# A change to a kernel

A Trainium2 kernel in raw Bass. Each change is traced through the code before it is run; then its result is given, and at the end why.

## The inputs

The reference program's inputs, by name, type and shape:

~~~text
x: float32 [6144, 128]
adj: int32 [6144, 6144]
L0_gnn_input: float32 [6144, 128]
L0_gnn_weight: float32 [128, 128]
L1_gnn_attn: float32 [256, 1]
L2_gnn_W: float32 [128, 128]
L2_gnn_a: float32 [256, 1]
L3_gnn_Ws: float32 [128, 128]
L3_gnn_a: float32 [256, 1]
~~~

## The kernel

This version passes the check below. Parts that the changes do not touch are left out, as marked.

~~~python
import concourse.bass as bass
from concourse import mybir
from contextlib import ExitStack
F32, I32, U32, BF16 = mybir.dt.float32, mybir.dt.int32, mybir.dt.uint32, mybir.dt.bfloat16
ALU, ACT, AX = mybir.AluOpType, mybir.ActivationFunctionType, mybir.AxisListType
P = 128
N = 6144
D = 128
T = N // P
BANK = 512
CH = N // BANK
TPC = BANK // P
LAYERS = 4
SLOPE = 0.2
EPS = 1e-5
PENALTY = [-1e30, -1e9, -9e15, -9e15]
SCALE = [1.0 / 0.07, 1.0, 1.0, 1.0]
def general_path(nc, r, adj_d, x_d, inp_d, out_d):
    X, H, HT, VAL, COL, ADJ, PEN = r.region
    E, QT, PT = HT, H, PEN
    x3 = lambda b: b[:, :].rearrange("p (t d) -> p t d", d=D)
    adj_v = adj_d.rearrange("(p t) j -> p t j", t=T)
    row_major = lambda d: d.rearrange("(p t) d -> p t d", t=T)
    g = r.general
    def values(L):
        return x3(H) if L == 1 else x3(VAL)
    def sp(eng):
        eng.dma_start(x3(X), row_major(x_d)).then_inc(g["x_loaded"], 16)
        eng.dma_start(x3(VAL), row_major(inp_d)).then_inc(g["x_loaded"], 16)
        for L in range(LAYERS):
            with eng.Fori(0, T) as t:
                eng.wait_ge(g["penalty_ready"], t + (L * T + 1))
                eng.dma_start(ADJ[:, :].rearrange("p (o j) -> p o j", o=1).bitcast(I32),
                              adj_v[:, bass.ds(t, 1), :]).then_inc(g["adj_loaded"], 16)
        eng.wait_ge(g["row_done"], LAYERS * T)
        eng.dma_start(row_major(out_d), x3(X)).then_inc(g["stored"], 16)
        eng.wait_ge(g["stored"], 16)
    def vector(eng):
        n = [0]
        def link(ins):
            n[0] += 1
            ins.then_inc(g["vector_step"], 1)
            eng.wait_ge(g["vector_step"], n[0])
        nc.vector.memset(r.scrap[:], 0.0).then_inc(g["penalty_ready"], 1)
        eng.wait_ge(g["x_loaded"], 32)
        evac = 0
        for L in range(LAYERS):
# ... lines 48 to 52 left out
            link(nc.vector.tensor_tensor(h, x3(X), r.mean[:].unsqueeze(2).to_broadcast((P, T, D)), ALU.subtract))
            link(nc.vector.tensor_tensor(x3(PEN), h, h, ALU.mult))
            nc.vector.reduce_sum(r.var[:], x3(PEN), AX.X).then_inc(g["var_ready"], 1)
            eng.wait_ge(g["std_ready"], L + 1)
            link(nc.vector.reciprocal(r.rstd[:], r.std[:]))
            nc.vector.scalar_tensor_tensor(out=h, in0=h, scalar=0.0, in1=r.rstd[:].unsqueeze(2).to_broadcast((P, T, D)),
                                           op0=ALU.max, op1=ALU.mult).then_inc(g["h_ready"], 1)
            for c in range(CH):
                eng.wait_ge(g["psum_filled"], evac + 1)
                nc.vector.tensor_copy(HT[:, c * BANK:(c + 1) * BANK], r.ps[c % 4][:, :]).then_inc(g["psum_emptied"], 1)
                evac += 1
            if L == 0:
                for dst in (QT, COL):
                    for c in range(CH):
                        eng.wait_ge(g["psum_filled"], evac + 1)
                        nc.vector.tensor_copy(dst[:, c * BANK:(c + 1) * BANK], r.ps[c % 4][:, :]).then_inc(g["psum_emptied"], 1)
                        evac += 1
            else:
                for t in range(T):
                    eng.wait_ge(g["psum_filled"], evac + 1)
# ... lines 73 to 81 left out
            if L:
                eng.wait_ge(g["psum_emptied"], evac)
            per = 6 if L else 4
            base = n[0]
            with eng.Fori(0, T) as t:
                k = [0]
                def step(ins):
                    k[0] += 1
                    ins.then_inc(g["vector_step"], 1)
                    eng.wait_ge(g["vector_step"], t * per + (base + k[0]))
                eng.wait_ge(g["adj_loaded"], t * 16 + 16 * (L * T + 1))
                nc.vector.tensor_scalar(PEN[:, :], ADJ[:, :].bitcast(I32), 0.0, PENALTY[L], ALU.is_le, ALU.mult).then_inc(g["penalty_ready"], 1)
                if L == 0:
                    nc.vector.tensor_copy(r.query[:], QT[:, bass.ds(t * P, P)]).then_inc(g["query_ready"], 1)
                eng.wait_ge(g["penalty_ready"], t + (L * T + 2))
                if L:
                    step(nc.vector.tensor_scalar(E[:, :], COL[:, :], r.score[:, bass.ds(t, 1), 0], None, ALU.add))
                    step(nc.vector.scalar_tensor_tensor(out=E[:, :], in0=E[:, :], scalar=SLOPE, in1=E[:, :], op0=ALU.mult, op1=ALU.max))
                else:
                    eng.wait_ge(g["scores_ready"], t * CH + CH)
                step(nc.vector.tensor_tensor(E[:, :].rearrange("i (t p) -> i t p", t=T), E[:, :].rearrange("i (t p) -> i t p", t=T),
                                             PEN[:, :].rearrange("i (p t) -> i t p", t=T), ALU.add))
                step(nc.vector.reduce_max(r.rowmax[:], E[:, :], AX.X))
                nc.vector.tensor_scalar(E[:, :], E[:, :], r.rowmax[:, 0:1], SCALE[L], ALU.subtract, ALU.mult).then_inc(g["masked"], 1)
                eng.wait_ge(g["aggregated"], t + (L * T + 1))
                step(nc.vector.reciprocal(r.rz[:], r.z[:]))
                step(nc.vector.tensor_scalar(r.agg[:], r.ps[4][:, 0:D], r.rz[:, 0:1], None, ALU.mult))
                xt = x3(X)[:, bass.ds(t, 1), :]
                nc.vector.tensor_tensor(xt, xt, r.agg[:].rearrange("p (o d) -> p o d", o=1), ALU.add).then_inc(g["row_done"], 1)
                assert k[0] == per
            n[0] = base + T * per
    def scalar(eng):
        eng.wait_ge(r.eps_ready, 1)
        for L in range(LAYERS):
            eng.wait_ge(g["var_ready"], L + 1)
            nc.scalar.activation(r.std[:], r.var[:], ACT.Sqrt, bias=r.eps[:, 0:1], scale=1.0 / D).then_inc(g["std_ready"], 1)
            with eng.Fori(0, T) as t:
                if L == 0:
# ... lines 120 to 127 left out
    def tensor(eng):
        eng.wait_ge(r.weights_ready, r.WEIGHTS_READY)
        filled = 0
        def fill(bank_free):
            if bank_free > 4:
                eng.wait_ge(g["psum_emptied"], bank_free - 4)
        for L in range(LAYERS):
# ... lines 135 to 145 left out
            if L == 0:
# ... lines 147 to 150 left out
                for c in range(CH):
# ... lines 152 to 155 left out
                    filled += 1
            else:
                for t in range(T):
                    fill(filled + 1)
                    lo = D if L == 1 else 0
                    nc.tensor.matmul(r.ps[t % 4][:, lo:D + 2], HT[:, t * P:(t + 1) * P], r.wext[L][:, lo:D + 2], start=True, stop=True).then_inc(g["psum_filled"], 1)
                    filled += 1
# ... lines 163 to 167 left out
            with eng.Fori(0, T) as t:
# ... lines 169 to 185 left out
                last.then_inc(g["aggregated"], 1)
    return sp, vector, scalar, tensor
ARENA = 7 * N + 840
SEG = 3
SW = N // SEG
FOUND = 8
SLOTS = 12
SLOT_TILES = [43, 30, 17, 8, 4, 2] + [1] * (SLOTS - 6)
ZERO_T = 40
ZT = T - ZERO_T
ZERO_ROWS = 960
SKIP = ZT * P - ZERO_ROWS
CLASSES = 8
REC = 272
REC_Q, REC_NB, REC_ID = D, 2 * D, 2 * D + SLOTS
ROW = D + 2
ROW0 = D + 1
CHUNKS = [(0, 1, 12), (1, 1, 6), (2, 2, 5), (4, 4, 4), (8, 5, 3), (13, 4, 3), (17, 7, 2), (24, 6, 2), (30, 5, 1), (35, 5, 1), (40, 4, 1), (44, 4, 0)]
NC = len(CHUNKS)
RING = 3
CAP = 20
GROUP = 3
def chunk_tiles(c):
    t0, n, k = CHUNKS[c]
    return [t for t in range(t0, t0 + n) if t < SLOT_TILES[0]]
def chunk_groups(c):
    t0, n, k = CHUNKS[c]
    return [list(range(t, min(t + GROUP, t0 + n))) for t in range(t0, t0 + n, GROUP)]
ORDER = [[8, 9, 7, 10, 11, 6, 5, 4, 3, 2, 1, 0], [8, 9, 7, 6, 5, 4, 3, 2, 1, 0, 10, 11]] + 2 * [[8, 9, 7, 10, 11, 6, 5, 4, 3, 2, 1, 0]]
PARTS = [(30, 35), (35, 40), (24, 30), (40, 48), (0, 24)]
NG = sum(len(chunk_groups(c)) for c in range(NC))
TURN = [[sum(CHUNKS[c][2] > 0 for c in ORDER[L][:n]) + L * (NC - 1) for n in range(NC)] for L in range(LAYERS)]
GATHERS = [len(chunk_tiles(c)) * CHUNKS[c][2] for c in range(NC)]
DENSE_FIRST = 2
def stage_order(s):
    return ORDER[s - 1]
def groups_before(s, n):
    return sum(len(chunk_groups(c)) for c in stage_order(s)[:n])
DENSE = [list(range(n * T // (NC - 2), (n + 1) * T // (NC - 2))) for n in range(NC - 2)] + 2 * [[]]
def fast_path(nc, r, adj_d, x_d, inp_d, out_d, rec_d, tab_d):
    f = r.fast
    A = r.arena
    at = [0]
    def take(start, size):
        assert start + size <= ARENA, (start, size)
        return A[:, start:start + size]
    adjb = [take(i * N, N).bitcast(I32) for i in range(3)]
    mask_w = SEG * (SW + FOUND) // 2
# ... lines 234 to 238 left out
    recp = take(0, T * REC).rearrange("p (t c) -> p t c", t=T)
    xp = recp[:, :, 0:D]
    o = T * REC
    v_even1 = take(o, T * (ROW + 1)).rearrange("p (t c) -> p t c", t=T)
# ... lines 243 to 251 left out
    o += 2 * GROUP * D
    prod = take(o, CAP * D)
    assert o + CAP * D <= o_inp
    ZW = ZT * P
    DB = 4
    s_row, m_row, *db = [take(o_inp + i * ZW, ZW) for i in range(DB + 2)]
    vals = [None, v_odd, v_even, v_odd]
    row_major = lambda d: d.rearrange("(p t) d -> p t d", t=T)
    adj_v = adj_d.rearrange("(p t) j -> p t j", t=T)
    def dense_out(t):
        q = t - ZERO_T
        return r.ps[4 + q // 3][:, q % 3 * (D + 1):(q % 3 + 1) * (D + 1)]
    def sp(eng):
        eng.dma_start(rec[:, :, 0:D], row_major(x_d)).then_inc(f["x_loaded"], 16)
# ... lines 266 to 281 left out
        for s in (1, 2, 3):
            for i, c in enumerate(stage_order(s)):
                t0, n, k = CHUNKS[c]
                eng.wait_ge(f["projected_copied"], (s - 1) * NG + groups_before(s, i + 1))
                eng.dma_start(row_major(tab_d[s])[:, t0:t0 + n, :], vals[s][:, t0:t0 + n, :]).then_inc(f["table_written"], 16)
    def gpsimd(eng):
        nc.gpsimd.iota(r.own_id[:], pattern=[[1, T]], base=0, channel_multiplier=T).then_inc(f["id_ready"], 1)
        eng.memset(r.tri[:], 1.0).then_inc(f["pool_step"], 1)
        eng.wait_ge(f["pool_step"], 1)
        eng.affine_select(out=r.tri[:], in_=r.tri[:], compare_op=ALU.is_gt, fill=0.0, base=0,
                          pattern=[[1, P]], channel_multiplier=-1).then_inc(f["tri_ready"], 1)
        eng.wait_ge(f["place_ready"], 1)
        for t in range(T):
            nc.gpsimd.indirect_dma_start(out=rec_d[:, :], out_offset=bass.IndirectOffsetOnAxis(ap=r.place[:, t:t + 1], axis=0),
                                         in_=rec[:, t, :], in_offset=None).then_inc(f["rec_scattered"], 16)
        for L in range(LAYERS):
            if L == 0:
                eng.wait_ge(f["index_ready"], 1)
                eng.wait_ge(f["table0_written"], 16)
            else:
                eng.wait_ge(f["places_ready"], NC - 1)
                eng.wait_ge(f["table_written"], 16 * NC * L)
            width = ROW if L else ROW0
            index = r.index if L else r.index0
            for n, c in enumerate(ORDER[L]):
                k = CHUNKS[c][2]
                g = TURN[L][n]
                if L == 0 and n:
                    eng.wait_ge(f["index_ready"], 1 + [lo <= CHUNKS[c][0] < hi for lo, hi in PARTS].index(True))
                if k and g >= RING:
                    eng.wait_ge(f["rows_used"], g - RING + 1)
                for i, t in enumerate(chunk_tiles(c)):
                    for s in range(k):
                        w = (i * k + s) * width
                        nc.gpsimd.indirect_dma_start(out=gat[g % RING][:, w:w + width], out_offset=None, in_=tab_d[L][:, :],
                                                     in_offset=bass.IndirectOffsetOnAxis(ap=index[:, t, s:s + 1], axis=0)
                                                     ).then_inc(f["gathered%d" % (g % RING)], 16)
                if L == LAYERS - 1 and n >= 2:
                    store(eng, n - 2)
        for n in (NC - 2, NC - 1):
            store(eng, n)
        eng.wait_ge(f["stored"], 16 * T)
    def store(eng, n):
        eng.wait_ge(f["chunk_done"], (LAYERS - 1) * NC + n + 1)
        c = ORDER[LAYERS - 1][n]
        for t in range(CHUNKS[c][0], CHUNKS[c][0] + CHUNKS[c][1]):
            nc.gpsimd.indirect_dma_start(out=out_d[:, :], out_offset=bass.IndirectOffsetOnAxis(ap=r.own_p[:, t:t + 1], axis=0),
                                         in_=xp[:, t, :], in_offset=None).then_inc(f["stored"], 16)
    def vector(eng):
        n = [0]
        def link(ins):
            n[0] += 1
            ins.then_inc(f["vector_step"], 1)
            eng.wait_ge(f["vector_step"], n[0])
        V = nc.vector
        V.memset(r.minus_half[:], -0.5)
# ... lines 338 to 353 left out
        eng.wait_ge(f["x_std_ready"], 1)
        link(V.reciprocal(r.rstd[:], r.std[:]))
        V.scalar_tensor_tensor(out=r.shift[:], in0=r.mv[:, :, 0], scalar=-1.0, in1=r.rstd[:], op0=ALU.mult, op1=ALU.mult).then_inc(f["x_norm_ready"], 1)
        eng.wait_ge(f["id_ready"], 1)
        V.tensor_copy(rec[:, :, REC_ID], r.own_id[:])
        V.memset(rec[:, :, REC_ID + 1:REC], 0.0)
        V.memset(r.cum[:, 0:1], 0.0)
        with eng.Fori(0, T // 2) as i:
            eng.sem_clear(f["search_step"])
            k = [0]
            def step(ins):
                k[0] += 1
                ins.then_inc(f["search_step"], 1)
                return k[0]
            for b in range(2):
                for s in range(SEG):
# ... lines 370 to 374 left out
            V.memset(r.scrap[:], 0.0)
            done = step(V.tensor_tensor(r.number[:], r.found[:], r.seg_base[:], ALU.add))
            eng.wait_ge(f["search_step"], done)
            done = step(V.scalar_tensor_tensor(out=r.number[:], in0=r.found[:], scalar=float(SW), in1=r.number[:], op0=ALU.is_lt, op1=ALU.mult))
            eng.wait_ge(f["search_step"], done)
            high = [step(V.max(out=r.best[:, b, 0:8], in_=r.number[:, b, :])) for b in range(2)]
            rest = []
            for b in range(2):
                eng.wait_ge(f["search_step"], high[b])
                rest.append(step(V.match_replace(out=r.number2[:, b, :], in_to_replace=r.best[:, b, 0:8], in_values=r.number[:, b, :], imm_value=0.0)))
            for b in range(2):
                eng.wait_ge(f["search_step"], rest[b])
                done = step(V.max(out=r.best[:, b, 8:16], in_=r.number2[:, b, :]))
            eng.wait_ge(f["search_step"], done)
            done = step(V.tensor_copy(rec[:, bass.ds(i * 2, 2), REC_NB:REC_NB + SLOTS], r.best[:, :, 0:SLOTS]))
            eng.wait_ge(f["search_step"], done)
        eng.wait_ge(f["mask_made"], T * SEG)
        link(V.reduce_sum(r.deg[:], r.cnt[:], AX.X))
        link(V.tensor_scalar(r.deg[:], r.deg[:], float(N), 0.5, ALU.add, ALU.mult))
        for i in range(CLASSES):
            deg = CLASSES - 1 - i
            last = V.tensor_scalar(r.ind[:, i, :], r.deg[:], float(deg), None, ALU.is_ge if i == 0 else ALU.is_equal)
        link(last)
        V.memset(r.scrap[:], 0.0).then_inc(f["classes_ready"], 1)
        eng.wait_ge(f["ranks_ready"], 1)
        ind = r.ind[:, :, :].rearrange("p c t -> p (c t)")
        CT = CLASSES * T
        link(V.tensor_tensor_scan(out=r.cum[:, 1:CT + 1], data0=r.onesrow[:], data1=r.ps[1][:, 0:CT], initial=0.0, op0=ALU.mult, op1=ALU.add))
        link(V.tensor_tensor(r.rank[:], r.cum[:, 0:CT], r.ps[0][:, 0:CT], ALU.add))
        link(V.tensor_tensor(r.rank[:], r.rank[:], ind, ALU.mult))
        link(V.reduce_sum(r.posf[:], r.rank[:, :].rearrange("p (c t) -> p t c", t=T), AX.X))
        link(V.tensor_copy(r.posi[:], r.posf[:]))
        V.tensor_scalar(r.low[:], r.posi[:], P - 1, None, ALU.bitwise_and)
        link(V.tensor_scalar(r.high[:], r.posi[:], 7, None, ALU.arith_shift_right))
        eng.wait_ge(f["inp_loaded"], 16)
        eng.wait_ge(f["x_query_ready"], T)
        link(V.scalar_tensor_tensor(out=inp[:, :, D], in0=r.low[:], scalar=float(T), in1=r.high[:], op0=ALU.mult, op1=ALU.add))
        V.tensor_copy(r.place[:], inp[:, :, D]).then_inc(f["place_ready"], 1)
        link(V.tensor_scalar(r.cnt[:], r.cnt[:], float(2 * FOUND - SW), None, ALU.is_gt))
        link(V.tensor_reduce(r.bad2[:, 0:1], r.cnt[:], AX.XY, ALU.max))
        link(V.tensor_scalar(r.deg[:], r.deg[:], float(SLOTS), None, ALU.is_gt))
        link(V.reduce_max(r.bad2[:, 1:2], r.deg[:], AX.X))
        V.tensor_tensor(r.bad[:], r.bad2[:, 0:1], r.bad2[:, 1:2], ALU.add).then_inc(f["bad_ready"], 1)
        eng.wait_ge(f["bad_summed"], 1)
        cum_end = r.cum[:, 1:CT + 1].rearrange("p (c t) -> p c t", t=T)[:, :, T - 1]
        link(V.tensor_tensor(r.over[:, 0:CLASSES - 1], cum_end[:, 0:CLASSES - 1], r.caps[:, 0:CLASSES - 1], ALU.is_gt))
        link(V.tensor_scalar(r.over[:, CLASSES - 1:CLASSES], cum_end[:, CLASSES - 2:CLASSES - 1], float(N - ZERO_ROWS), None, ALU.is_lt))
        link(V.reduce_sum(r.bad2[:, 0:1], r.over[:], AX.X))
        link(V.tensor_tensor(r.bad2[:, 1:2], r.bad2[:, 0:1], r.ps[2][:, 0:1], ALU.add))
        V.tensor_copy(r.flag[:], r.bad2[:, 1:2]).then_inc(f["flag_ready"], 1)
        for i, (lo, hi) in enumerate(PARTS):
            eng.wait_ge(f["rec_loaded%d" % i], 16)
            nb = recp[:, lo:hi, REC_NB:REC_NB + SLOTS]
            V.tensor_scalar(r.index0[:, lo:hi, :], nb, -1.0, 0.0, ALU.add, ALU.max).then_inc(f["index_ready"], 1)
            V.tensor_copy(r.own_p[:, lo:hi], recp[:, lo:hi, REC_ID])
            V.tensor_scalar(r.pen[:, lo:hi, :], nb, 0.0, -1e30, ALU.is_le, ALU.mult)
            V.tensor_scalar(r.has[:, lo:hi], recp[:, lo:hi, REC_NB], 0.0, None, ALU.is_gt)
            link(V.tensor_scalar(r.empty[:, lo:hi], recp[:, lo:hi, REC_NB], 0.0, None, ALU.is_le))
        V.memset(v_odd1[:, :, 0:1], 1.0)
        def stats(c):
            t0, m, k = CHUNKS[c]
            for t in range(t0, t0 + m):
                last = V.bn_stats(r.bn[:, t, :], xp[:, t, :])
            link(last)
            for t in range(t0, t0 + m):
                last = V.bn_aggr(r.mv[:, t, :], r.bn[:, t, :])
            last.then_inc(f["stats_ready"], 1)
        def finish_norm(s, n_):
            t0, m, k = CHUNKS[stage_order(s)[n_]]
            eng.wait_ge(f["std_ready"], (s - 1) * NC + n_ + 1)
            link(V.reciprocal(r.rstd[:, t0:t0 + m], r.std[:, t0:t0 + m]))
            V.scalar_tensor_tensor(out=r.shift[:, t0:t0 + m], in0=r.mv[:, t0:t0 + m, 0], scalar=-1.0, in1=r.rstd[:, t0:t0 + m],
                                   op0=ALU.mult, op1=ALU.mult).then_inc(f["norm_ready"], 1)
        arrived = [0] * RING
        def chunk_scores(L, at_):
            c = ORDER[L][at_]
            t0, m, k = CHUNKS[c]
            m = len(chunk_tiles(c))
            g = TURN[L][at_]
            if not k:
                return
            arrived[g % RING] += 16 * GATHERS[c]
            w = ROW if L else ROW0
            rows = gat[g % RING][:, 0:m * k * w].rearrange("p (t k w) -> p t k w", t=m, k=k)
            e = r.e[g % 2][:, 0:m * k].rearrange("p (t k) -> p t k", k=k)
            eng.wait_ge(f["gathered%d" % (g % RING)], arrived[g % RING])
            if L == 0:
                q = recp[:, t0:t0 + m, REC_Q:REC_Q + D].unsqueeze(2).to_broadcast((P, m, k, D))
                pr = prod[:, 0:m * k * D].rearrange("p (t k d) -> p t k d", t=m, k=k)
                link(V.tensor_tensor(pr, rows[:, :, :, 0:D], q, ALU.mult))
                V.tensor_copy(r.index[:, t0:t0 + m, 0:k], rows[:, :, :, D]).then_inc(f["places_ready"], 1)
                link(V.reduce_sum(e, pr, AX.X))
            else:
                link(V.tensor_tensor(e, rows[:, :, :, D + 1], vals[L][:, t0:t0 + m, D].unsqueeze(2).to_broadcast((P, m, k)), ALU.add))
                link(V.scalar_tensor_tensor(out=e, in0=e, scalar=SLOPE, in1=e, op0=ALU.mult, op1=ALU.max))
            link(V.tensor_tensor(e, e, r.pen[:, t0:t0 + m, 0:k], ALU.add))
            mx = r.mx[:, 0:m]
            link(V.reduce_max(mx, e, AX.X))
            V.tensor_tensor(e, e, mx.unsqueeze(2).to_broadcast((P, m, k)), ALU.subtract).then_inc(f["scores_ready"], 1)
        def chunk_sum(L, at_):
            c = ORDER[L][at_]
            t0, m, k = CHUNKS[c]
            if k:
                neighbour_sum(L, c, TURN[L][at_])
                V.memset(r.used_mark[:], 0.0).then_inc(f["rows_used"], 1)
            if c >= NC - 2:
                no_neighbours(L, range(t0, t0 + m))
        def neighbour_sum(L, c, g):
            t0, m, k = CHUNKS[c]
            m = len(chunk_tiles(c))
            w = ROW if L else ROW0
            rows = gat[g % RING][:, 0:m * k * w].rearrange("p (t k w) -> p t k w", t=m, k=k)
            ef = r.e[g % 2]
            e = ef[:, 0:m * k].rearrange("p (t k) -> p t k", k=k)
            scored[0] += 1
            eng.wait_ge(f["exp_ready"], scored[0])
            link(V.reduce_sum(r.mx[:, 0:m], e, AX.X))
            link(V.reciprocal(r.mx[:, 0:m], r.mx[:, 0:m]))
            if t0 + m > ZERO_T:
                link(V.tensor_tensor(r.mx[:, 0:m], r.mx[:, 0:m], r.has[:, t0:t0 + m], ALU.mult))
            link(V.tensor_tensor(e, e, r.mx[:, 0:m].unsqueeze(2).to_broadcast((P, m, k)), ALU.mult))
            for s in range(k):
                for i in range(m):
                    last = V.scalar_tensor_tensor(out=xp[:, t0 + i, :], in0=rows[:, i, s, 0:D], scalar=ef[:, i * k + s:i * k + s + 1],
                                                  in1=xp[:, t0 + i, :], op0=ALU.mult, op1=ALU.add)
                if s < k - 1:
                    link(last)
            link(last)
        def no_neighbours(L, tiles):
            if L == 1:
                eng.wait_ge(f["dense_used"], T)
                for t in tiles:
                    last = V.reciprocal(r.zr[:, t - ZERO_T:t - ZERO_T + 1], dense_out(t)[:, 0:1])
                link(last)
                zr = r.zr[:, tiles[0] - ZERO_T:tiles[-1] - ZERO_T + 1]
                link(V.tensor_tensor(zr, zr, r.empty[:, tiles[0]:tiles[-1] + 1], ALU.mult))
            else:
                eng.wait_ge(f["mean_ready"], 1 + (L + 1) // 2)
            for t in tiles:
                row, w = (dense_out(t)[:, 1:D + 1], r.zr[:, t - ZERO_T:t - ZERO_T + 1]) if L == 1 else (r.meanrow[:], r.empty[:, t:t + 1])
                last = V.scalar_tensor_tensor(out=xp[:, t, :], in0=row, scalar=w, in1=xp[:, t, :], op0=ALU.mult, op1=ALU.add)
            link(last)
        def dense(tiles):
            for j in tiles:
                eng.wait_ge(f["dense_added"], j + 1)
                b = db[j % DB][:, SKIP:]
                link(V.scalar_tensor_tensor(out=b, in0=b, scalar=SLOPE, in1=b, op0=ALU.mult, op1=ALU.max))
                V.scalar_tensor_tensor(out=b, in0=b, scalar=PENALTY[1], in1=m_row[:, SKIP:], op0=ALU.add, op1=ALU.subtract).then_inc(f["dense_shifted"], 1)
        scored = [0]
        for L in range(LAYERS):
            if L == 1:
                eng.wait_ge(f["projected_copied"], NG)
                link(V.reduce_max(r.dmax[:], vals[1][:, :, D + 1], AX.X))
                V.memset(r.scrap[:], 0.0).then_inc(f["target_max"], 1)
                for b in db:
                    last = V.memset(b[:, 0:SKIP], 1.0)
                eng.wait_ge(f["target_max_turned"], 1)
                link(V.reduce_max(r.dmax_one[:], r.ps[7][0:1, 0:P], AX.X))
                V.memset(r.scrap[:], 0.0).then_inc(f["target_max"], 1)
                eng.wait_ge(f["target_max_turned"], 2)
                link(V.tensor_copy(r.dmax_all[:], r.ps[7][:, P:P + 1]))
            for c in range(NC):
                if L == 1 and c == 0:
                    link(V.tensor_scalar(m_row, s_row, r.dmax_all[:, 0:1], None, ALU.add))
                    link(V.scalar_tensor_tensor(out=m_row, in0=m_row, scalar=SLOPE, in1=m_row, op0=ALU.mult, op1=ALU.max))
                    link(V.tensor_scalar(m_row, m_row, PENALTY[1], None, ALU.add))
                chunk_scores(L, c)
                if c and L < LAYERS - 1:
                    finish_norm(L + 1, c - 1)
                if L == 1:
                    dense(DENSE[c][:DENSE_FIRST])
                chunk_sum(L, c)
                V.memset(r.scrap[:], 0.0).then_inc(f["chunk_done"], 1)
                if L < LAYERS - 1:
                    stats(ORDER[L][c])
                if L == 1:
                    dense(DENSE[c][DENSE_FIRST:])
            if L < LAYERS - 1:
                finish_norm(L + 1, NC - 1)
    def scalar(eng):
        S = nc.scalar
        eng.wait_ge(f["x_stats_ready"], 1)
        S.activation(r.std[:], r.mv[:, :, 1], ACT.Sqrt, bias=r.eps[:, 0:1]).then_inc(f["x_std_ready"], 1)
        eng.wait_ge(f["x_norm_ready"], 1)
        with eng.Fori(0, T // 6) as i:
            for u in range(6):
                def sign(s):
                    eng.wait_ge(f["adj_loaded%d%d" % (u % 3, s)], i * 32 + (16 * (u // 3) + 16))
                    S.activation(mask[u % 2][:, s, 0:SW], adjb[u % 3][:, s * SW:(s + 1) * SW], ACT.Sign, bias=r.minus_half[:, 0:1],
                                 accum_out=r.cnt[:, bass.ds(i * 6 + u, 1), s]).then_inc(f["mask_made"], 1)
                eng.wait_ge(f["mask_free"], i * 6 + (u + 1))
                sign(0)
                S.activation(r.query[:].rearrange("p (o d) -> p o d", o=1), rec[:, bass.ds(i * 6 + u, 1), 0:D], ACT.Relu, bias=r.shift[:, bass.ds(i * 6 + u, 1)],
                             scale=r.rstd[:, bass.ds(i * 6 + u, 1)]).then_inc(f["x_h_ready"], 1)
                sign(1)
                eng.wait_ge(f["x_turned"], i * 6 + (u + 1))
                S.copy(r.wa[:], r.ps[0][:, 0:D]).then_inc(f["x_turned_copied"], 1)
                sign(2)
                eng.wait_ge(f["x_projected"], i * 6 + (u + 1))
                S.copy(rec[:, bass.ds(i * 6 + u, 1), REC_Q:REC_Q + D], r.ps[2][:, 0:D].rearrange("p (o d) -> p o d", o=1)).then_inc(f["x_query_ready"], 1)
        def std(s, n):
            t0, m, k = CHUNKS[stage_order(s)[n]]
            eng.wait_ge(f["stats_ready"], (s - 1) * NC + n + 1)
            S.activation(r.std[:, t0:t0 + m], r.mv[:, t0:t0 + m, 1], ACT.Sqrt, bias=r.eps[:, 0:1]).then_inc(f["std_ready"], 1)
        def project(s, n):
            groups = chunk_groups(stage_order(s)[n])
            eng.wait_ge(f["norm_ready"], (s - 1) * NC + n + 1)
            for i in range(len(groups) + 2):
                if i < len(groups):
                    G = (s - 1) * NG + groups_before(s, n) + i
                    if G >= 2:
                        eng.wait_ge(f["turned"], G - 1)
                    for q, t in enumerate(groups[i]):
                        h = vals[1][:, t, 0:D] if s == 1 else hb[G % 2][:, q, :]
                        last = S.activation(h, xp[:, t, :], ACT.Relu, bias=r.shift[:, t:t + 1], scale=r.rstd[:, t:t + 1])
                    last.then_inc(f["h_ready"], 1)
                if 0 <= i - 1 < len(groups):
                    G = (s - 1) * NG + groups_before(s, n) + i - 1
                    w = len(groups[i - 1]) * D
                    eng.wait_ge(f["turned"], G + 1)
                    if G >= 2:
                        eng.wait_ge(f["projected"], G - 1)
                    S.copy(htb[G % 2][:, 0:w], r.ps[G % 2][:, 0:w]).then_inc(f["turned_copied"], 1)
                if 0 <= i - 2 < len(groups):
                    G = (s - 1) * NG + groups_before(s, n) + i - 2
                    ts = groups[i - 2]
                    eng.wait_ge(f["projected"], G + 1)
                    lo = D if s == 1 else 0
                    src = r.ps[2 + G % 2][:, 0:len(ts) * ROW].rearrange("p (t w) -> p t w", w=ROW)[:, :, lo:ROW]
                    dst = vals[s][:, ts[0]:ts[0] + len(ts), lo:ROW]
                    if s == 1 and ts[0] >= ZERO_T:
                        q = (ts[0] - ZERO_T) * P
                        S.copy(s_row[:, q:q + len(ts) * P], r.ps[5][:, 0:len(ts) * P])
                    S.copy(dst, src).then_inc(f["projected_copied"], 1)
        def mean(n, L):
            eng.wait_ge(f["mean_summed"], n)
            if n > 1:
                eng.wait_ge(f["chunk_done"], L * NC)
            S.mul(r.meanrow[:], r.ps[4][:, 0:D], 1.0 / N).then_inc(f["mean_ready"], 1)
        def dense_add(j):
            if j >= T:
                return
            if j >= DB:
                eng.wait_ge(f["dense_used"], j - DB + 1)
            S.activation(db[j % DB][:, SKIP:], s_row[:, SKIP:], ACT.Identity, bias=vals[1][:, j, D + 1:D + 2]).then_inc(f["dense_added"], 1)
        def dense_exp(j):
            eng.wait_ge(f["dense_shifted"], j + 1)
            S.activation(db[j % DB][:, SKIP:], db[j % DB][:, SKIP:], ACT.Exp).then_inc(f["dense_exp"], 1)
        scored = 0
        for L in range(LAYERS):
            if L != 1:
                mean(1 + (L + 1) // 2, L)
            for c in range(NC):
                g = TURN[L][c]
                m = GATHERS[ORDER[L][c]]
                if m:
                    scored += 1
                    eng.wait_ge(f["scores_ready"], scored)
                    S.activation(r.e[g % 2][:, 0:m], r.e[g % 2][:, 0:m], ACT.Exp, scale=SCALE[L]).then_inc(f["exp_ready"], 1)
                def dense(i):
                    for j in DENSE[c][i:i + 1]:
                        dense_add(j + 2)
                        dense_exp(j)
                if L == 1:
                    if c == 0:
                        dense_add(0)
                        dense_add(1)
                    for i in range(DENSE_FIRST):
                        dense(i)
                if L < LAYERS - 1:
                    if c:
                        project(L + 1, c - 1)
                    std(L + 1, c)
                if L == 1:
                    for i in range(DENSE_FIRST, len(DENSE[c])):
                        dense(i)
            if L < LAYERS - 1:
                project(L + 1, NC - 1)
    def tensor(eng):
        M = nc.tensor
        eng.wait_ge(r.weights_ready, r.WEIGHTS_READY)
        with eng.Fori(0, T) as t:
            eng.wait_ge(f["x_h_ready"], t + 1)
            M.transpose(r.ps[0][:, 0:P], r.query[:], r.ident[:]).then_inc(f["x_turned"], 1)
            eng.wait_ge(f["x_turned_copied"], t + 1)
            M.matmul(r.ps[2][:, 0:D], r.wa[:], r.w0[:], start=True, stop=True).then_inc(f["x_projected"], 1)
        eng.wait_ge(f["tri_ready"], 1)
        eng.wait_ge(f["classes_ready"], 1)
        CT = CLASSES * T
        ind = r.ind[:, :, :].rearrange("p c t -> p (c t)")
        M.matmul(r.ps[1][:, 0:CT], r.ones_half[:], ind, start=True, stop=True)
        M.matmul(r.ps[0][:, 0:CT], r.tri[:], ind, start=True, stop=True).then_inc(f["ranks_ready"], 1)
        eng.wait_ge(f["bad_ready"], 1)
        M.matmul(r.ps[2][:, 0:1], r.ones[:], r.bad[:], start=True, stop=True).then_inc(f["bad_summed"], 1)
        def project(s, n):
            groups = chunk_groups(stage_order(s)[n])
            for i in range(len(groups) + 1):
                if i < len(groups):
                    G = (s - 1) * NG + groups_before(s, n) + i
                    eng.wait_ge(f["h_ready"], G + 1)
                    if G >= 2:
                        eng.wait_ge(f["turned_copied"], G - 1)
                    for q, t in enumerate(groups[i]):
                        h = vals[1][:, t, 0:D] if s == 1 else hb[G % 2][:, q, :]
                        last = M.transpose(r.ps[G % 2][:, q * P:(q + 1) * P], h, r.ident[:])
                    last.then_inc(f["turned"], 1)
                if i >= 1:
                    G = (s - 1) * NG + groups_before(s, n) + i - 1
                    ts = groups[i - 1]
                    eng.wait_ge(f["turned_copied"], G + 1)
                    if G >= 2:
                        eng.wait_ge(f["projected_copied"], G - 1)
                    if s == 1 and ts[0] >= ZERO_T:
                        if ts[0] > ZERO_T:
                            eng.wait_ge(f["projected_copied"], G)
                        M.matmul(r.ps[5][:, 0:len(ts) * P], r.source_rep[:], htb[G % 2][:, 0:len(ts) * P], start=True, stop=True)
                    lo = D if s == 1 else 0
                    for q, t in enumerate(ts):
                        last = M.matmul(r.ps[2 + G % 2][:, q * ROW + lo:(q + 1) * ROW], htb[G % 2][:, q * P:(q + 1) * P],
                                        r.wext[s][:, lo:ROW], start=True, stop=True)
                    last.then_inc(f["projected"], 1)
        for L in range(LAYERS):
            if L != 1:
                if L == 0:
                    eng.wait_ge(f["inp_loaded"], 16)
                else:
                    eng.wait_ge(f["projected_copied"], L * NG)
                v = inp if L == 0 else vals[L]
                if L == 2:
                    eng.wait_ge(f["chunk_done"], 2 * NC)
                for t in range(T):
                    last = M.matmul(r.ps[4][:, 0:D], r.ones[:], v[:, t, 0:D], start=(t == 0), stop=(t == T - 1))
                last.then_inc(f["mean_summed"], 1)
            if L == 1:
# ... lines 709 to 711 left out
                M.matmul(r.ps[7][:, P:P + 1], r.ones[0:1, :], r.dmax_one[:], start=True, stop=True).then_inc(f["target_max_turned"], 1)
            for c in range(NC):
                def dense(i):
                    for j in DENSE[c][i:i + 1]:
                        eng.wait_ge(f["dense_exp"], j + 1)
                        if j == 0:
                            eng.wait_ge(f["mean_ready"], 1)
                            for b in range(4, 7):
                                M.matmul(r.ps[b][:, :], r.zeros[:], db[0][:, 0:BANK], start=True, stop=False, skip_group_check=True)
                        for t in range(ZERO_T, T):
                            q = (t - ZERO_T) * P
                            last = M.matmul(dense_out(t), db[j % DB][:, q:q + P], v_odd1[:, j, 0:D + 1], start=False, stop=(j == T - 1), skip_group_check=True)
                        last.then_inc(f["dense_used"], 1)
                if L == 1:
                    for i in range(DENSE_FIRST):
                        dense(i)
                if L < LAYERS - 1 and c:
                    project(L + 1, c - 1)
                if L == 1:
                    for i in range(DENSE_FIRST, len(DENSE[c])):
                        dense(i)
            if L < LAYERS - 1:
                project(L + 1, NC - 1)
    return sp, gpsimd, vector, scalar, tensor
class Names:
    pass
def semaphores(nc, ctx, prefix, names):
    return {name: ctx.enter_context(nc.semaphore(prefix + name)) for name in names.split()}
def setup(nc, r, w0_d, attn_d, w2_d, a2_d, w3_d, a3_d):
    def sp(eng):
        eng.dma_start(r.w0[:], w0_d).then_inc(r.weights_loaded, 16)
        for k in range(2):
            eng.dma_start(r.wext[1][:, D + k:D + k + 1], attn_d[k * D:(k + 1) * D, :]).then_inc(r.weights_loaded, 16)
        for L, w, a in ((2, w2_d, a2_d), (3, w3_d, a3_d)):
            eng.dma_start(r.wext[L][:, 0:D], w).then_inc(r.weights_loaded, 16)
            eng.dma_start(r.arow[L][:], a.rearrange("n o -> (o n)").partition_broadcast(P)).then_inc(r.weights_loaded, 16)
    def gpsimd(eng):
        eng.memset(r.ident[:], 0.0).then_inc(r.ident_ready, 1)
        eng.wait_ge(r.ident_ready, 1)
        eng.affine_select(out=r.ident[:], in_=r.ident[:], compare_op=ALU.not_equal, fill=1.0, base=0,
                          pattern=[[-1, P]], channel_multiplier=1).then_inc(r.weights_ready, 1)
    def vector(eng):
# ... lines 754 to 756 left out
        for L in (2, 3):
            for k in range(2):
                nc.vector.tensor_tensor(r.wa[:], r.wext[L][:, 0:D], r.arow[L][:, k * D:(k + 1) * D], ALU.mult).then_inc(r.setup_step, 1)
                n += 1
                eng.wait_ge(r.setup_step, n)
# ... lines 762 to 764 left out
        for L in (1, 2, 3):
# ... lines 766 to 770 left out
        nc.vector.memset(r.onesrow[:], 1.0)
    return sp, gpsimd, vector
def gnn_kernel(nc, x, adj, inp, w0, attn, w2, a2, w3, a3, out):
    ctx = ExitStack()
    with ctx:
        def sb(name, shape, dt=F32):
            return ctx.enter_context(nc.sbuf_tensor(name, shape, dt))
        def dram(name, shape):
            return nc.dram_tensor(name, shape, F32, kind="Internal").ap()
        r = Names()
        r.weights_loaded, r.weights_ready, r.ident_ready, r.eps_ready, r.setup_step = (
            ctx.enter_context(nc.semaphore(n)) for n in ("weights_loaded", "weights_ready", "ident_ready", "eps_ready", "setup_step"))
        r.arena = sb("arena", [P, ARENA])
        r.region = [r.arena[:, i * N:(i + 1) * N] for i in range(7)]
        r.ps = [ctx.enter_context(nc.psum_tensor(f"ps{i}", [P, BANK], F32)) for i in range(8)]
        r.w0 = sb("w0", [P, D])
        r.wext = [None] + [sb(f"wext{L}", [P, D + 2]) for L in (1, 2, 3)]
        r.arow = [None, None] + [sb(f"arow{L}", [P, 2 * D]) for L in (2, 3)]
        r.target_rep = [None] + [sb(f"target_rep{L}", [P, P]) for L in (1, 2, 3)]
        r.wa, r.ident, r.query, r.agg = (sb(n, [P, P]) for n in ("wa", "ident", "query", "agg"))
        r.eps, r.scrap, r.used_mark, r.rowmax, r.negmax, r.z, r.rz = (sb(n, [P, 1]) for n in ("eps", "scrap", "used_mark", "rowmax", "negmax", "z", "rz"))
        r.mean, r.var, r.std, r.rstd = (sb(n, [P, T]) for n in ("mean", "var", "std", "rstd"))
        r.score = sb("score", [P, T, 2])
        r.WEIGHTS_READY = 5
# ... lines 795 to 819 left out
        names = ("adj_loaded00 adj_loaded01 adj_loaded02 adj_loaded10 adj_loaded11 adj_loaded12 adj_loaded20 "
                 "adj_loaded21 adj_loaded22 bad_ready bad_summed chunk_done classes_ready dense_added "
                 "dense_exp dense_shifted dense_used exp_ready flag_ready gathered0 gathered1 "
                 "gathered2 h_ready id_ready index_ready inp_loaded mask_free mask_made "
                 "mean_ready mean_summed norm_ready place_ready places_ready pool_step projected "
                 "projected_copied ranks_ready rec_loaded0 rec_loaded1 rec_loaded2 rec_loaded3 rec_loaded4 "
                 "rec_scattered rows_used scores_ready search_step stats_ready std_ready stored "
                 "table0_written table_written target_max target_max_turned tri_ready turned turned_copied "
                 "vector_step x_h_ready x_loaded x_norm_ready x_projected x_query_ready x_stats_ready "
                 "x_std_ready x_turned x_turned_copied ")
        r.fast = semaphores(nc, ctx, "f_", names)
        rec_d = dram("records", (N, REC))
        tab_d = [dram(f"table{L}", (N, ROW if L else ROW0)) for L in range(LAYERS)]
        r.general = semaphores(nc, ctx, "g_", "x_loaded adj_loaded penalty_ready row_done stored vector_step var_ready std_ready h_ready "
                               "psum_filled psum_emptied query_ready score_filled scores_ready masked probs_ready probs_turned turned_copied aggregated")
        setup_sp, setup_pool, setup_dve = setup(nc, r, w0, attn, w2, a2, w3, a3)
# ... lines 836 to 838 left out
        def otherwise(eng, program):
            eng.wait_ge(r.fast["stored"], 16 * T)
            no_room = eng.value_load(r.flag[0:1, 0:1])
            with eng.If(no_room > 0):
                program(eng)
        @block.sync
        def _(sp):
            setup_sp(sp)
            f_sp(sp)
            otherwise(sp, g_sp)
        @block.gpsimd
        def _(pool):
            setup_pool(pool)
            f_pool(pool)
        @block.vector
        def _(dve):
            setup_dve(dve)
            f_dve(dve)
            otherwise(dve, g_dve)
        @block.scalar
        def _(act):
            act.wait_ge(r.eps_ready, 1)
            f_act(act)
            otherwise(act, g_act)
        @block.tensor
        def _(pe):
            f_pe(pe)
            otherwise(pe, g_pe)
_INS = ["x", "adj", "L0_gnn_input", "L0_gnn_weight", "L1_gnn_attn", "L2_gnn_W", "L2_gnn_a", "L3_gnn_Ws", "L3_gnn_a"]
def kernel(**inputs):
# ... lines 869 to 874 left out
    for name in _INS:
        a = _np.ascontiguousarray(inputs[name])
        arrays[f"in_{name}"] = a
        args.append(nc.dram_tensor(f"in_{name}", a.shape, _mybir.dt.from_np(a.dtype), kind="ExternalInput").ap())
    args.append(nc.dram_tensor("out_x", (N, D), _mybir.dt.float32, kind="ExternalOutput").ap())
    gnn_kernel(nc, *args)
    r = _run(nc, [arrays], core_ids=[0])
    return r.results[0]["out_x"]
~~~

## The check

Each version is built for the chip and then run in the instruction-level simulator with its race detector on. The run must end, and the outputs must be finite and agree with the reference within bounds. A version can fail by a data race, a semaphore race, a deadlock, NaN or inf, wrong values, a read of memory that it has not written, or a refusal by the build. The simulator fills memory that was never written with NaN and refuses most reads of bytes that still belong to an earlier tile.

## Change 1, to the kernel above

~~~diff
--- before.py
+++ after.py
@@ -493,6 +493,23 @@
             if t0 + m > ZERO_T:
                 link(V.tensor_tensor(r.mx[:, 0:m], r.mx[:, 0:m], r.has[:, t0:t0 + m], ALU.mult))
             link(V.tensor_tensor(e, e, r.mx[:, 0:m].unsqueeze(2).to_broadcast((P, m, k)), ALU.mult))
+            if m == 1:
+                sums = (xp[:, t0, :], prod[:, 0:D])
+                done = []
+                for s in range(k):
+                    if s >= 2:
+                        eng.wait_ge(f["vector_step"], done[s - 2])
+                    if s == 1:
+                        ins = V.tensor_scalar(sums[1], rows[:, 0, s, 0:D], ef[:, s:s + 1], None, ALU.mult)
+                    else:
+                        ins = V.scalar_tensor_tensor(out=sums[s % 2], in0=rows[:, 0, s, 0:D], scalar=ef[:, s:s + 1],
+                                                     in1=sums[s % 2], op0=ALU.mult, op1=ALU.add)
+                    n[0] += 1
+                    ins.then_inc(f["vector_step"], 1)
+                    done.append(n[0])
+                eng.wait_ge(f["vector_step"], n[0])
+                link(V.tensor_tensor(sums[0], sums[0], sums[1], ALU.add))
+                return
             for s in range(k):
                 for i in range(m):
                     last = V.scalar_tensor_tensor(out=xp[:, t0 + i, :], in0=rows[:, i, s, 0:D], scalar=ef[:, i * k + s:i * k + s + 1],
@@ -538,10 +555,11 @@
                     link(V.tensor_scalar(m_row, s_row, r.dmax_all[:, 0:1], None, ALU.add))
                     link(V.scalar_tensor_tensor(out=m_row, in0=m_row, scalar=SLOPE, in1=m_row, op0=ALU.mult, op1=ALU.max))
                     link(V.tensor_scalar(m_row, m_row, PENALTY[1], None, ALU.add))
+                    dense(DENSE[0][:DENSE_FIRST])
                 chunk_scores(L, c)
                 if c and L < LAYERS - 1:
                     finish_norm(L + 1, c - 1)
-                if L == 1:
+                if L == 1 and c:
                     dense(DENSE[c][:DENSE_FIRST])
                 chunk_sum(L, c)
                 V.memset(r.scrap[:], 0.0).then_inc(f["chunk_done"], 1)
@@ -595,6 +613,8 @@
                     if G >= 2:
                         eng.wait_ge(f["projected"], G - 1)
                     S.copy(htb[G % 2][:, 0:w], r.ps[G % 2][:, 0:w]).then_inc(f["turned_copied"], 1)
+                if s == 2 and n == NC - 2 and i == len(groups):
+                    std(s, NC - 1)
                 if 0 <= i - 2 < len(groups):
                     G = (s - 1) * NG + groups_before(s, n) + i - 2
                     ts = groups[i - 2]
@@ -626,25 +646,30 @@
                 mean(1 + (L + 1) // 2, L)
             for c in range(NC):
                 g = TURN[L][c]
+                def dense(i):
+                    for j in DENSE[c][i:i + 1]:
+                        dense_add(j + 2)
+                        dense_exp(j)
+                def dense_first():
+                    for i in range(DENSE_FIRST):
+                        dense(i)
+                if L == 1 and c == 0:
+                    eng.wait_ge(f["projected_copied"], NG)
+                    dense_add(0)
+                    dense_add(1)
+                    dense_first()
                 m = GATHERS[ORDER[L][c]]
                 if m:
                     scored += 1
                     eng.wait_ge(f["scores_ready"], scored)
                     S.activation(r.e[g % 2][:, 0:m], r.e[g % 2][:, 0:m], ACT.Exp, scale=SCALE[L]).then_inc(f["exp_ready"], 1)
-                def dense(i):
-                    for j in DENSE[c][i:i + 1]:
-                        dense_add(j + 2)
-                        dense_exp(j)
-                if L == 1:
-                    if c == 0:
-                        dense_add(0)
-                        dense_add(1)
-                    for i in range(DENSE_FIRST):
-                        dense(i)
+                if L == 1 and c:
+                    dense_first()
                 if L < LAYERS - 1:
                     if c:
                         project(L + 1, c - 1)
-                    std(L + 1, c)
+                    if L != 1 or c < NC - 1:
+                        std(L + 1, c)
                 if L == 1:
                     for i in range(DENSE_FIRST, len(DENSE[c])):
                         dense(i)
~~~

### Trace

1. The diff, hunk by hunk.
 a. `neighbour_sum`: new `m == 1` branch with two accumulators, `xp[:, t0, :]` and `prod[:, 0:D]`, semaphore `vector_step`, list `done`, then a final add and `return`.
 b. Vector main loop: at L=1, c=0, `dense(DENSE[0][:DENSE_FIRST])` moves ahead of `chunk_scores`. It touches `db`, `m_row`, `dense_added` and `dense_shifted`.
 c. Scalar `project`: `std(2, NC - 1)` goes inside `project(2, NC - 2)`, touching `stats_ready`, `std_ready` and `r.std`.
 d. Scalar main loop: at L=1, c=0, a new wait `projected_copied >= NG`, then the first dense work ahead of the Exp of the scores. The old `std` call is skipped at L=1, c=11.

2. Which chunks take the new branch? `m` is `len(chunk_tiles(c))`. Chunks 0 (t0=0, k=12) and 1 (t0=1, k=6) give 1. Chunk 10 has tiles 40, 41, 42, so m=3; chunk 11 has k=0 and never arrives. Both k are at least 2, so `sums[1]` is always initialised at s=1 before the final add reads it. With m=1, the weight of neighbour s is at `ef[:, s]`, equal to the old `i * k + s` with i=0. The row slice `rows[:, 0, s, 0:D]` is the old one too.

3. Chunk 0 by hand, with n[0]=B on entry. s=0: xp accumulates and increments to B+1. s=1: `prod` is overwritten by a product and increments to B+2. s=2 waits B+1, reads and writes xp, B+3. s=3 waits B+2, reads and writes prod, B+4. A middle trip, s=7, waits B+6, the completion of s=5, the previous writer of prod. s=11 waits B+10, the completion of s=9. Then `eng.wait_ge(f["vector_step"], n[0])` waits B+12, and the linked add takes B+13. Every read after write has a wait. The sum is the same one reassociated, so values move only by rounding.

4. Can another increment satisfy one of these waits? At s=2 both B+1 and B+2 may be outstanding. All increments of `vector_step` are VectorE's, attached to VectorE instructions. The Trainium skill, in its PSUM page, describes the VectorE queue as strict FIFO, and engine-attached updates fire on completion. Value B+1 therefore belongs to s=0. The printed search loop has the same shape: two `V.max` steps are issued, then `high[0]` is awaited while the second may be in flight, under the same detector. The count stays consistent because the branch updates `n[0]` itself and later links continue from it.

5. Is `prod` free there? At L=0, chunk 1 sits at position 10 and chunk 0 at position 11. `chunk_scores` writes `pr` with a link and reads it with the linked `reduce_sum(e, pr)` before `chunk_sum` runs. The next `chunk_scores` writes `prod` only after the linked final add. At L≥1 the scores do not touch it. The assertion `o + CAP * D <= o_inp` keeps it below `s_row`, `m_row` and `db`, and `o` has advanced past the earlier buffers. Some layout lines are left out, but every L=0 chunk with neighbours already used this prefix.

6. Operands of the branch: `tensor_scalar` with a `[P,1]` fp32 SBUF scalar and a None second scalar is a form used elsewhere. Everything starts at partition 0, so both SBUF inputs share a quadrant. The early return skips no signal: `rows_used` is in `chunk_sum`, after the final link, when all twelve row reads are complete. The `has` multiply lies above the branch, and `t0 + m > 40` is false anyway.

7. Early dense work on ScalarE. `DENSE[0]` is tiles 0 to 3. New order: wait `projected_copied >= NG`, add 0, add 1, add 2, exp 0, add 3, exp 1, then the wait on scores. VectorE runs shift 0 and shift 1 before its scores, waiting for `dense_added` 1 and 2. Add 0 and add 1 wait only on `projected_copied`; exp 0 needs `dense_shifted` 1, exp 1 needs 2. Adds 2 and 3 are below DB=4 and need no `dense_used`. No cycle: VectorE first needs `target_max_turned` from TensorE, which depends on stage 1 projections that ScalarE has finished issuing.

8. Does `dense_add(0)` read finished data? It reads `s_row` and `vals[1][:, j, D + 1]`, both written by ScalarE in `project(1, ...)`. Formerly the scores wait carried this through VectorE's `projected_copied` wait. Now ScalarE waits for NG itself. Each `s_row` copy precedes an incrementing copy on the same FIFO engine, and the stage 1 increments total exactly NG, stage 2 starting later on ScalarE. Closed.

9. Could the earlier `db` writes hit the old `inp` region in use? The L=0 mean matmuls are covered by ScalarE's `mean_summed >= 1`. The table 0 export is covered by `table0_written`, then gathers, then VectorE's scores and norms; ScalarE has waited `norm_ready >= 12` in `project(1, 11)`. That wait also covers all VectorE reads of `inp` in order. VectorE's memsets touch columns 0:64, while the adds touch SKIP=64 onward. m_row's three links precede VectorE's shift.

10. PSUM under the earlier Exp: TensorE still opens banks 4 to 6 after `dense_exp >= 1` and `mean_ready >= 1`. `dense_exp` 1 follows ScalarE's NG wait, so the `ps[5]` reads for `s_row` are complete. For c=0, i=2, `dense_add(4)` waits `dense_used >= 1`, issued by TensorE's unchanged first dense calls.

11. The moved `std`. `project(2, 10)` handles chunk 10: groups [40,41,42] and [43], so i=2 meets `len(groups)` once. `std(2, 11)` waits `stats_ready >= 24`. VectorE reaches that at L=1, position 11: `finish_norm(2, 10)` needs `std_ready >= 23`, already given by `std(2, 10)` in the previous ScalarE trip; it then gives the `norm_ready` that opened this project. Next, `no_neighbours` needs `dense_used >= 48`, completed in TensorE's c=9 trip. Nothing VectorE awaits is behind ScalarE's new position.

12. Does delaying the last copies of group 0 and 1 block TensorE in a cycle? TensorE may wait `projected_copied` for older groups, but VectorE's path to 24 needs no projection of chunk 10. The loop skips `std` at c=11, so `std_ready` gets 24 exactly once, for `finish_norm(2, 11)`. The write `r.std[:, 44:48]` follows the wait, and hence VectorE's old reads.

13. Weighing: no step left a fault. The riskiest new access is ScalarE's `dense_add(0)` read of `s_row` ahead of the scores, closed by `eng.wait_ge(f["projected_copied"], NG)`; next is the alternate accumulator, closed by `done[s - 2]` and the final wait. Left-out layout lines of the function keep a small doubt. The forecast is a pass.

Verdict before the run: it passes the check (chance of passing: 93 in 100).

### Result

The version passed the check.

## Why change 1 passed

A near version failed with a data race:

~~~text
RaceCondition: Single-core race (core 0)
READ(arena) without proper synchronization with prior op WRITE(arena) which is Activation instruction #409, but this READ is only synchronized with Activation instructions through #408.
Prior Instruction I-6002 : ACT TensorCopy wait:S[f_projected]>=22 out=[dt.float32@arena_set+19473:[[43848, 128], [1, 2]]] in=[dt.float32@ps3_set+128:[[512, 128], [1, 2]]]  update:S[f_projected_copied]++1
[cut]
~~~

From that version to this one:

~~~diff
--- before.py
+++ after.py
@@ -655,4 +655,5 @@
                         dense(i)
                 if L == 1 and c == 0:
+                    eng.wait_ge(f["projected_copied"], NG)
                     dense_add(0)
                     dense_add(1)
~~~

The easiest place to break is ScalarE's early `dense_add(0)` at L=1, c=0. It reads `s_row` and the bias `vals[1][:, 0, D + 1:D + 2]`, both written by ScalarE itself in `project(1, ...)`. In the old kernel `eng.wait_ge(f["scores_ready"], scored)` stood first. VectorE reached those scores only after its own `projected_copied` wait for NG, so order came through VectorE. The change moves the dense work ahead of that wait, and the new `eng.wait_ge(f["projected_copied"], NG)` replaces it.

The near version differs only by that line. Its message names the prior write: a copy gated by `S[f_projected]>=22`, from `ps3_set+128`, two columns wide, updating `f_projected_copied`. The chunk group counts 1+1+1+2+2+2+3+2+2+2+2+2 give NG = 22, so this is the last stage 1 group, G = 21, in bank 2 + 21 % 2 = 3. `ORDER[0]` ends with chunk 0, so it writes columns D and D + 1 of tile 0. The reader is not named; it is likely `dense_add(0)`'s bias read.

The deciding rule comes from the message: on ScalarE, as here, an earlier write orders nothing for a later read of the same bytes until a wait or an explicit drain covers its completion. The Trainium skill's Vector page agrees, reporting a stale ScalarE accumulator output used as the next op's `scale`.

On a chip. No chip run of this version is shown, and a pass in the simulator leaves that open.

The trace in hindsight. The forecast was right. Step 8 decided it: it asked whether `dense_add(0)` reads finished data, named the old protection through the scores, and closed the read with the new wait for NG. The near run confirms that this line is needed. Step 5 rested partly on left-out layout lines for where `prod` lies; the pass settles that doubt for the simulator. The pass also settles the alternating accumulators of steps 3 and 4 and the moved `std` of steps 11 and 12, again only for the simulator.

To carry over. When work on an engine is moved ahead of a cross-engine wait, list the same engine's earlier writes that this wait had covered indirectly, and check that the moved reads await those writes' completion, the last increment included.
